# A change to a kernel

A Trainium2 kernel in Tile for eight cores. Each change is traced through the code before it is run; then its result is given, and at the end why.

## The reference

~~~python
import numpy as np
import jax
import jax.numpy as jnp
def _softmax(x, axis=-1):
    return jax.nn.softmax(x, axis=axis)
def _gelu(x):
    return jax.nn.gelu(x, approximate=True)
def _silu(x):
    return jax.nn.silu(x)
def _sigmoid(x):
    return jax.nn.sigmoid(x)
def _layernorm(x, axis=-1, eps=1e-05):
    m = jnp.mean(x, axis=axis, keepdims=True)
    v = jnp.var(x, axis=axis, keepdims=True)
    return (x - m) / jnp.sqrt(v + eps)
def _scatter_add(tgt, idx, src, axis=0):
    return tgt.at[idx].add(src)
def _segment_sum(src, seg, n):
    return jax.ops.segment_sum(src, seg, n)
kernel_name = 'mk_seq_preln_d1_jaxref_r8_8ba3ef'
def setup_float32(seed: int=0):
    np.random.seed(seed)
    _w = jnp.asarray
    def _L0_attn_setup():
        import jax, jax.numpy as jnp
        import numpy as np
        B, S, IN_DIM, D_MODEL, NUM_HEADS = (4, 256, 128, 128, 16)
        HEAD_DIM = D_MODEL // NUM_HEADS
        CAUSAL = True
        NEG = -9000000000000000.0
        def _xavier(key, shape):
            fan_out, fan_in = shape
            limit = (6.0 / (fan_in + fan_out)) ** 0.5
            return jax.random.uniform(key, shape, jnp.float32, -limit, limit)
        key = jax.random.key(0)
        ks = jax.random.split(key, 5)
        x = jax.random.normal(ks[0], (B, S, IN_DIM), jnp.float32)
        Wq = _xavier(ks[1], (D_MODEL, IN_DIM))
        Wk = _xavier(ks[2], (D_MODEL, IN_DIM))
        Wv = _xavier(ks[3], (D_MODEL, IN_DIM))
        Wo = _xavier(ks[4], (D_MODEL, D_MODEL))
        bq = jnp.zeros((D_MODEL,), jnp.float32)
        bk = jnp.zeros((D_MODEL,), jnp.float32)
        bv = jnp.zeros((D_MODEL,), jnp.float32)
        bo = jnp.zeros((D_MODEL,), jnp.float32)
        return {'x': x, 'Wq': Wq, 'bq': bq, 'Wk': Wk, 'bk': bk, 'Wv': Wv, 'bv': bv, 'Wo': Wo, 'bo': bo}
    _L0_attn_in = _L0_attn_setup()
    def _L0_ffn_setup():
        import jax, jax.numpy as jnp
        import numpy as np
        D_MODEL, FF_DIM = (128, 256)
        N_SHARED, N_ROUTED, TOP_K = (1, 8, 2)
        BATCH, SEQ = (2, 256)
        key = jax.random.key(0)
        ks = jax.random.split(key, 8)
        init = lambda k, shape: jax.random.normal(k, shape, jnp.float32) * 0.02
        x = jax.random.normal(ks[0], (BATCH, SEQ, D_MODEL), jnp.float32)
        Wg = init(ks[1], (D_MODEL, N_ROUTED))
        Ws1 = init(ks[2], (D_MODEL, FF_DIM))
        Ws3 = init(ks[3], (D_MODEL, FF_DIM))
        Ws2 = init(ks[4], (FF_DIM, D_MODEL))
        We1 = init(ks[5], (N_ROUTED, D_MODEL, FF_DIM))
        We3 = init(ks[6], (N_ROUTED, D_MODEL, FF_DIM))
        We2 = init(ks[7], (N_ROUTED, FF_DIM, D_MODEL))
        return {'x': x, 'Wg': Wg, 'Ws1': Ws1, 'Ws3': Ws3, 'Ws2': Ws2, 'We1': We1, 'We3': We3, 'We2': We2}
    _L0_ffn_in = _L0_ffn_setup()
    _d = {'L0_attn_x': _L0_attn_in['x'], 'L0_attn_Wq': _L0_attn_in['Wq'], 'L0_attn_bq': _L0_attn_in['bq'], 'L0_attn_Wk': _L0_attn_in['Wk'], 'L0_attn_bk': _L0_attn_in['bk'], 'L0_attn_Wv': _L0_attn_in['Wv'], 'L0_attn_bv': _L0_attn_in['bv'], 'L0_attn_Wo': _L0_attn_in['Wo'], 'L0_attn_bo': _L0_attn_in['bo'], 'L0_ffn_Wg': _L0_ffn_in['Wg'], 'L0_ffn_Ws1': _L0_ffn_in['Ws1'], 'L0_ffn_Ws3': _L0_ffn_in['Ws3'], 'L0_ffn_Ws2': _L0_ffn_in['Ws2'], 'L0_ffn_We1': _L0_ffn_in['We1'], 'L0_ffn_We3': _L0_ffn_in['We3'], 'L0_ffn_We2': _L0_ffn_in['We2']}
    _x0 = _d['L0_attn_x']
    _d['L0_attn_x'] = jax.random.normal(jax.random.fold_in(jax.random.key(0), 1), (4, 1024, 128), dtype=_x0.dtype)
    del _x0
    return _d
def reference_float32(L0_attn_x, L0_attn_Wq, L0_attn_bq, L0_attn_Wk, L0_attn_bk, L0_attn_Wv, L0_attn_bv, L0_attn_Wo, L0_attn_bo, L0_ffn_Wg, L0_ffn_Ws1, L0_ffn_Ws3, L0_ffn_Ws2, L0_ffn_We1, L0_ffn_We3, L0_ffn_We2):
    def _L0_attn_ref(x, Wq, bq, Wk, bk, Wv, bv, Wo, bo):
        import jax, jax.numpy as jnp
        import numpy as np
        B, S, IN_DIM, D_MODEL, NUM_HEADS = (4, 256, 128, 128, 16)
        HEAD_DIM = D_MODEL // NUM_HEADS
        CAUSAL = True
        NEG = -9000000000000000.0
        def _xavier(key, shape):
            fan_out, fan_in = shape
            limit = (6.0 / (fan_in + fan_out)) ** 0.5
            return jax.random.uniform(key, shape, jnp.float32, -limit, limit)
        batch, seq, _ = x.shape
        q = x @ Wq.T + bq
        k = x @ Wk.T + bk
        v = x @ Wv.T + bv
        def split(t):
            return t.reshape(batch, seq, NUM_HEADS, HEAD_DIM).transpose(0, 2, 1, 3)
        q, k, v = (split(q), split(k), split(v))
        scores = jnp.einsum('bhqd,bhkd->bhqk', q, k) / jnp.sqrt(jnp.float32(HEAD_DIM))
        if CAUSAL:
            mask = jnp.tril(jnp.ones((seq, seq), bool))
            scores = jnp.where(mask, scores, jnp.float32(NEG))
        attn = jax.nn.softmax(scores, axis=-1)
        out = jnp.einsum('bhqk,bhkd->bhqd', attn, v)
        out = out.transpose(0, 2, 1, 3).reshape(batch, seq, D_MODEL)
        return out @ Wo.T + bo
    def _L0_ffn_ref(x, Wg, Ws1, Ws3, Ws2, We1, We3, We2):
        import jax, jax.numpy as jnp
        import numpy as np
        D_MODEL, FF_DIM = (128, 256)
        N_SHARED, N_ROUTED, TOP_K = (1, 8, 2)
        BATCH, SEQ = (2, 256)
        B, S, d = x.shape
        E = Wg.shape[1]
        xf = x.reshape(-1, d)
        T = xf.shape[0]
        gates = jax.nn.sigmoid(xf @ Wg)
        vals, idx = jax.lax.top_k(gates, TOP_K)
        vals = vals / vals.sum(axis=-1, keepdims=True)
        w = jnp.zeros((T, E), x.dtype).at[jnp.arange(T)[:, None], idx].add(vals)
        shared = jax.nn.silu(xf @ Ws1) * (xf @ Ws3) @ Ws2
        h = jax.nn.silu(jnp.einsum('td,edf->tef', xf, We1)) * jnp.einsum('td,edf->tef', xf, We3)
        routed = jnp.einsum('tef,efd,te->td', h, We2, w)
        out = (shared + routed) / (N_SHARED + TOP_K)
        return out.reshape(B, S, d)
    x = L0_attn_x
    x = x + _L0_attn_ref(_layernorm(x, axis=-1), L0_attn_Wq, L0_attn_bq, L0_attn_Wk, L0_attn_bk, L0_attn_Wv, L0_attn_bv, L0_attn_Wo, L0_attn_bo)
    x = x + _L0_ffn_ref(_layernorm(x, axis=-1), L0_ffn_Wg, L0_ffn_Ws1, L0_ffn_Ws3, L0_ffn_Ws2, L0_ffn_We1, L0_ffn_We3, L0_ffn_We2)
    return x
_drawn_inputs = setup_float32
def setup_float32(seed=0):
    import zlib
    import numpy as np
    out = dict(_drawn_inputs(seed))
    spreads = {'L0_attn_bq': (0.0, 0.664),
     'L0_attn_bk': (0.0, 0.8),
     'L0_attn_bv': (0.0, 0.1),
     'L0_attn_bo': (0.0, 0.1)}
    factors = {'L0_ffn_Wg': 8.0,
     'L0_ffn_Ws1': 8.0,
     'L0_ffn_Ws3': 8.0,
     'L0_ffn_Ws2': 8.0,
     'L0_ffn_We1': 8.0,
     'L0_ffn_We3': 8.0,
     'L0_ffn_We2': 8.0}
    for name, (base, spread) in spreads.items():
        noise = np.random.default_rng([zlib.crc32(name.encode()), seed]).standard_normal(out[name].shape)
        drawn = base * np.exp(spread * noise) if base else spread * noise
        out[name] = jnp.asarray(drawn.astype(out[name].dtype))
    for name, factor in factors.items():
        out[name] = (out[name] * factor).astype(out[name].dtype)
    return out
def setup_inputs():
    return {k: jnp.asarray(v).astype(jnp.bfloat16) for k, v in setup_float32(0).items()}
def reference(**inputs):
    out = reference_float32(**{k: v.astype(jnp.float32) for k, v in inputs.items()})
    return jax.tree.map(lambda v: v.astype(jnp.bfloat16), out)
~~~

## The kernel

This version passes the check below.

~~~python
from contextlib import ExitStack
import ml_dtypes
import numpy as np
from concourse import bass, mybir
BF = mybir.dt.bfloat16
FH = mybir.dt.float16
F32 = mybir.dt.float32
ACT = mybir.ActivationFunctionType
ALU = mybir.AluOpType
ENG = mybir.EngineType
EPS = 1e-5
H, NS = 16, 4
MASKED = -60000.0
SCALE = 1.0 / float(np.sqrt(8.0))
def input_shard_spec():
    return {"L0_attn_x": (("core_a", "core_b"), None, None)}
def kernel(tc, ins, outs):
    nc = tc.nc
    out = outs[0]
    x = ins["L0_attn_x"]
    par = nc.gpsimd.partition_id() & 1
    par_pe = {}
    k = np.arange(128)[:, None]
    i = np.arange(64)[None, :]
    masks = np.stack([np.where(k <= 2 * i + p, 0.0, MASKED) for p in range(2)], 0).astype(np.float16)
    mask_d = nc.inline_tensor(masks, name="causal_masks")
    hm = np.zeros((128, H, 128), np.float16)
    for h in range(H):
        hm[8 * h : 8 * h + 8, h, :] = 1.0
    hm_d = nc.inline_tensor(hm, name="head_masks")
    eyes = np.stack([np.eye(128, dtype=ml_dtypes.bfloat16).view(np.float16), np.eye(128, dtype=np.float16)], 1)
    id_d = nc.inline_tensor(eyes, name="idents_bf_fh")
    sel = np.zeros((128, 8, 128), np.float16)
    for e in range(8):
        sel[e, e, :] = 1.0
    sel_d = nc.inline_tensor(sel, name="expert_sel")
    with ExitStack() as st:
        cp = st.enter_context(tc.sbuf_pool(name="const", bufs=1))
        wk = st.enter_context(tc.sbuf_pool(name="work", bufs=2))
        pp = st.enter_context(tc.sbuf_pool(name="probs", bufs=8))
        sm = st.enter_context(tc.sbuf_pool(name="small", bufs=4))
        psS = st.enter_context(tc.psum_pool(name="psS", bufs=3))
        psA = st.enter_context(tc.psum_pool(name="psA", bufs=1))
        tl = st.enter_context(tc.sbuf_pool(name="tail", bufs=8))
        x4 = st.enter_context(tc.sbuf_pool(name="x2", bufs=NS))
        x_sb = cp.tile([128, 8, 128], BF, name="x_sb")
        xv = x[0].rearrange("(s p) d -> p s d", p=128)
        idents = cp.tile([128, 2, 128], FH, name="idents")
        ident, idh = idents[:, 0, :].bitcast(BF), idents[:, 1, :]
        wraw = cp.tile([128, 4, 128], BF, name="wraw")
        bqk = cp.tile([128, 2], BF, name="bqk")
        hmask = cp.tile([128, H, 128], FH, name="hmask")
        bvo = cp.tile([128, 2, 128], BF, name="bvo")
        cmask = cp.tile([128, 64], FH, name="cmask")
        xq = cp.tile([128, NS, 128], BF, name="xq")
        wg = cp.tile([128, 8], BF, name="wg")
        esel = cp.tile([128, 8, 128], FH, name="esel")
        wgtw = [cp.tile([128, 128], FH, name=f"wgtw{j}") for j in range(NS)]
        w1 = cp.tile([128, 9, 256], BF, name="w1")
        w3 = cp.tile([128, 9, 256], BF, name="w3")
        w2 = cp.tile([128, 9, 2, 128], BF, name="w2")
        def attn_in(nm):
            return ins["L0_attn_" + nm]
        def ffn_in(nm):
            return ins["L0_ffn_" + nm]
        nc.sync.dma_start(out=x_sb[:, 0:2, :], in_=xv[:, 0:2, :])
        nc.scalar.dma_start(out=idents[:], in_=id_d[:, :, :])
        nc.sync.dma_start(out=wraw[:, 0, :], in_=attn_in("Wq")[:, :])
        nc.scalar.dma_start(out=wraw[:, 1, :], in_=attn_in("Wk")[:, :])
        nc.sync.dma_start(out=bqk[:, 0:1], in_=attn_in("bq")[:, None])
        nc.sync.dma_start(out=bqk[:, 1:2], in_=attn_in("bk")[:, None])
        nc.sync.dma_start(out=hmask[:, 0:8, :], in_=hm_d[:, 0:8, :])
        nc.gpsimd.dma_start(out=cmask[:], in_=mask_d[bass.ds(par, 1), :, :].rearrange("o k i -> (o k) i"))
        nc.sync.dma_start(out=x_sb[:, 2:4, :], in_=xv[:, 2:4, :])
        nc.sync.dma_start(out=wraw[:, 2, :], in_=attn_in("Wv")[:, :])
        nc.sync.dma_start(out=bvo[:, 0, :], in_=attn_in("bv")[None, :].to_broadcast([128, 128]))
        nc.sync.dma_start(out=hmask[:, 8:16, :], in_=hm_d[:, 8:16, :])
        nc.sync.dma_start(out=x_sb[:, 4:8, :], in_=xv[:, 4:8, :])
        nc.sync.dma_start(out=wraw[:, 3, :], in_=attn_in("Wo")[:, :])
        nc.sync.dma_start(out=bvo[:, 1, :], in_=attn_in("bo")[None, :].to_broadcast([128, 128]))
        nc.gpsimd.dma_start(
            out=xq[:], in_=x[0].rearrange("(j p t) d -> p j t d", p=128, t=2)[:, :, bass.ds(par, 1), :].rearrange("p j t d -> p j (t d)")
        )
        nc.sync.dma_start(out=wg[:], in_=ffn_in("Wg")[:, :])
        nc.sync.dma_start(out=esel[:], in_=sel_d[:, :, :])
        nc.sync.dma_start(out=w1[:, 8, :], in_=ffn_in("Ws1")[:, :])
        nc.sync.dma_start(out=w3[:, 8, :], in_=ffn_in("Ws3")[:, :])
        nc.sync.dma_start(out=w2[:, 8], in_=ffn_in("Ws2").rearrange("(c f) d -> f c d", f=128))
        nc.sync.dma_start(out=w1[:, 0:8, :], in_=ffn_in("We1").rearrange("e d f -> d e f"))
        nc.sync.dma_start(out=w3[:, 0:8, :], in_=ffn_in("We3").rearrange("e d f -> d e f"))
        for c in range(2):
            nc.sync.dma_start(out=w2[:, 0:8, c, :], in_=ffn_in("We2").rearrange("e (c f) d -> c f e d", f=128)[c])
        euler = cp.tile([128, 8], F32, name="euler")
        nhalf = cp.tile([128, 8], F32, name="nhalf")
        vaug = cp.tile([128, 8, H, 9], BF, name="vaug")
        bqkf = cp.tile([128, 2], F32, name="bqkf")
        idf = cp.tile([128, 128], F32, name="idf")
        wT = cp.tile([128, 3, 128], BF, name="wT")
        woT = cp.tile([128, 128], F32, name="woT")
        epst = cp.tile([128, 1], F32, name="epst")
        xn = cp.tile([128, 8, 128], FH, name="xn")
        xT = cp.tile([128, 8, 128], FH, name="xT")
        kT = cp.tile([128, 8, 128], FH, name="kT")
        qm = [cp.tile([128, H, 128], FH, name=f"qm{j}") for j in range(NS)]
        mv = cp.tile([128, 8, 2], F32, name="mv")
        rstd = cp.tile([128, 8], F32, name="rstd")
        xb = cp.tile([128, NS, 128], F32, name="xb")
        osb = [cp.tile([128, 128], BF, name=f"osb{j}") for j in range(NS)]
        every = [cp.tile([128, 8, 128], BF, name=f"every{j}") for j in range(NS)]
        xTq = xT[:].rearrange("p s t -> p (s t)").rearrange("p (j i t) -> p j i t", j=NS, t=2)
        sched = ExitStack()
        sched.enter_context(tc.manual_schedule(engines={ENG.PE, ENG.Activation, ENG.DVE, ENG.Pool}))
        qs = {}
        def bn(src, mvt):
            stt = sm.tile([128, 6], F32, name="bnst")
            nc.vector.bn_stats(stt[:], src)
            nc.vector.bn_aggr(mvt, stt[:])
        sts = {}
        def p_stats1(j):
            sts[j] = sm.tile([128, 2, 6], F32, name="bnst2")
            for n in range(2):
                nc.vector.bn_stats(sts[j][:, n, :], x_sb[:, 2 * j + n, :])
        def p_stats2(j):
            for n in range(2):
                nc.vector.bn_aggr(mv[:, 2 * j + n, :], sts[j][:, n, :])
        def p_stats(j):
            p_stats1(j)
            p_stats2(j)
        def p_rstd_pool(j):
            sl = slice(2 * j, 2 * j + 2)
            ve = sm.tile([128, 2], F32, name="ve")
            nc.vector.tensor_scalar_add(ve[:], mv[:, sl, 1], EPS)
            nc.gpsimd.tensor_tensor(rstd[:, sl], ve[:], nhalf[:, 0:2], ALU.pow)
        def p_xn(j, eng):
            for s in (2 * j, 2 * j + 1):
                eng.tensor_scalar(xn[:, s, :], x_sb[:, s, :], mv[:, s, 0:1], rstd[:, s : s + 1], ALU.subtract, ALU.mult)
        def p_slot():
            return psS.tile([128, 2, 512], F32, tag="S", name="pro")
        def p_xT_mm(j, slot=None):
            pt = (slot or p_slot())[:, 0, 0:128].bitcast(FH).rearrange("p (s t) -> p s t", s=2)
            for s in (2 * j, 2 * j + 1):
                nc.tensor.transpose(pt[:, s - 2 * j, :], xn[:, s, :], idh)
            return pt
        def p_xT_cp(j, pt):
            nc.vector.tensor_copy(xT[:, 2 * j : 2 * j + 2, :], pt)
        def p_qk_mm(j, slot=None):
            pk = (slot or p_slot())[:, 0, :]
            nc.tensor.matmul(pk[:, 0:128], wT[:, 0, :], xTq[:, j, :, bass.ds(par_pe[0], 1)], start=True, stop=True)
            nc.tensor.matmul(pk[:, 256:512], wT[:, 1, :], xT[:, 2 * j : 2 * j + 2, :], start=True, stop=True)
            return pk
        def p_qk_cp(j, pk):
            q = wk.tile([128, 128], FH, name="q")
            qs[j] = q
            nc.vector.tensor_scalar_add(q[:], pk[:, 0:128], bqkf[:, 0:1])
            kp = pk[:, 256:512].rearrange("p (s t) -> p s t", s=2)
            kt = kT[:, 2 * j : 2 * j + 2, :]
            if j < 2:
                nc.scalar.activation(kt, kp, ACT.Identity, bias=bqkf[:, 1:2])
            else:
                nc.vector.tensor_scalar_add(kt, kp, bqkf[:, 1:2])
        def p_qm(j, eng, h0, n):
            eng.tensor_tensor(qm[j][:, h0 : h0 + n, :], qs[j][:].unsqueeze(1).to_broadcast([128, n, 128]), hmask[:, h0 : h0 + n, :], ALU.mult)
        def p_v_mm(j, slot=None):
            pv_ = (slot or p_slot())[:, 1, 0:256].rearrange("p (s t) -> p s t", s=2)
            for s in (2 * j, 2 * j + 1):
                nc.tensor.matmul(pv_[:, s - 2 * j, :], xT[:, s, :], wT[:, 2, :], start=True, stop=True)
            return pv_
        def p_v_cp(j, pv_):
            for s in (2 * j, 2 * j + 1):
                nc.vector.tensor_tensor(
                    vaug[:, s, :, 0:8],
                    pv_[:, s - 2 * j, :].rearrange("p (h d) -> p h d", h=H),
                    bvo[:, 0, :].rearrange("p (h d) -> p h d", h=H),
                    ALU.add,
                )
        def p_wT_mm(n, slot=None):
            pw = (slot or p_slot())[:, 0, 256:320].bitcast(BF)
            nc.tensor.transpose(pw, wraw[:, n, :], ident)
            return pw
        def p_wT_cp(n, pw):
            nc.vector.tensor_copy(woT[:] if n == 3 else wT[:, n, :], pw)
        units = []
        for j in range(NS):
            order = [2 * j, 2 * j + 1] + list(range(2 * j))
            for kb in order:
                if kb == 2 * j + 1:
                    units.append((j, kb, list(range(16)), 64))
                else:
                    units.append((j, kb, list(range(8)), 0))
                    units.append((j, kb, list(range(8, 16)), 0))
        n_u = len(units)
        s_tiles, p_tiles, pv_t = {}, {}, {}
        last_of = {j: max(u for u in range(n_u) if units[u][0] == j) for j in range(NS)}
        pv_left = {j: sum(len(un[2]) for un in units if un[0] == j) for j in range(NS)}
        pv_first = {j: True for j in range(NS)}
        def e_qk(u):
            j, kb, heads, c0 = units[u]
            n = len(heads)
            s = psS.tile([128, 1024], F32, tag="S", name="S")
            s_tiles[u] = s
            for g in range(2):
                hs = heads[g * n // 2 : (g + 1) * n // 2]
                m = kb >= 2 * j
                nc.tensor.matmul(
                    s[:, 512 * g : 512 * (g + 1)], kT[:, kb, :], qm[j][:, hs[0] : hs[-1] + 1, c0:128], start=True, stop=not m
                )
                if m:
                    sv = s[:, 512 * g : 512 * (g + 1)].rearrange("p (h q) -> p h q", h=n // 2)[:, :, 0:64]
                    nc.tensor.matmul(sv, idh, cmask[:].unsqueeze(1).to_broadcast([128, n // 2, 64]), start=False, stop=True)
        def e_exp(u):
            j, kb, heads, c0 = units[u]
            n, w = len(heads), 128 - c0
            p = pp.tile([128, n, w], BF, tag="P", name="P")
            p_tiles[u] = p
            nc.scalar.activation(p[:], s_tiles.pop(u)[:].rearrange("p (h q) -> p h q", h=n), ACT.Exp, scale=SCALE)
        def e_pv(u):
            j, kb, heads, c0 = units[u]
            if j not in pv_t:
                pv_t[j] = psA.tile([128, H, 9], F32, tag="pv", name="pv")
            p = p_tiles.pop(u)
            for a, h in enumerate(heads):
                pv_left[j] -= 1
                nc.tensor.matmul(
                    pv_t[j][c0:128, h, :], p[:, a, :], vaug[:, kb, h, :], start=pv_first[j], stop=pv_left[j] == 0, skip_group_check=True
                )
                pv_first[j] = False
        x1s, x2Ts, ys = {}, {}, {}
        def misc(shape, dt, name, j=0):
            return psA.tile(shape, dt, tag="pv" if j == NS - 1 else "misc", name=name)
        attn = {}
        def normalise(j):
            pv = pv_t[j]
            rl = sm.tile([128, H], F32, name="rl")
            a = wk.tile([128, H, 8], F32, name="a")
            attn[j] = a
            return [
                lambda: nc.vector.reciprocal(rl[:], pv[:, :, 8]),
                lambda: nc.vector.tensor_tensor(a[:], pv[:, :, 0:8], rl[:].unsqueeze(2).to_broadcast([128, H, 8]), ALU.mult),
            ]
        def g_post(j):
            a = attn[j]
            yield []
            pt = misc([128, 128], F32, "pat", j)
            nc.tensor.transpose(pt[:], a[:].rearrange("p h d -> p (h d)"), idf[:])
            yield None
            aT = wk.tile([128, 128], F32, name="aT")
            yield [lambda: nc.vector.tensor_copy(aT[:], pt[:])]
            po = misc([128, 128], F32, "po", j)
            nc.tensor.matmul(po[:], aT[:], woT[:], start=True, stop=True)
            yield None
            x1 = tl.tile([128, 128], F32, tag="x1", name="x1")
            x1s[j] = x1
            mv2 = sm.tile([128, 2], F32, name="mv2")
            stt = sm.tile([128, 6], F32, name="bnst")
            ve = sm.tile([128, 1], F32, name="ve2")
            yield [
                lambda: nc.vector.tensor_tensor(x1[:], po[:], xb[:, j, :], ALU.add),
                lambda: nc.vector.bn_stats(stt[:], x1[:]),
                lambda: nc.vector.bn_aggr(mv2[:], stt[:]),
                lambda: nc.vector.tensor_scalar_add(ve[:], mv2[:, 1:2], EPS),
            ]
            r2 = sm.tile([128, 1], F32, name="r2")
            nc.gpsimd.tensor_tensor(r2[:], ve[:], nhalf[:, 0:1], ALU.pow)
            yield None
            xn2 = wk.tile([128, 128], FH, name="xn2")
            x2T = x4.tile([128, 9, 128], FH, tag="x2T", name="x2T")
            x2Ts[j] = x2T
            yield [lambda: nc.vector.tensor_scalar(xn2[:], x1[:], mv2[:, 0:1], r2[:], ALU.subtract, ALU.mult)]
            pt2 = misc([128, 128], FH, "pt2", j)
            nc.tensor.transpose(pt2[:], xn2[:], idh)
            yield None
            yield [lambda: nc.vector.tensor_copy(x2T[:, 8, :], pt2[:])]
            pg = misc([128, 8], F32, "pg", j)
            pgs[j] = pg
            nc.tensor.matmul(pg[:], x2T[:, 8, :], wg[:], start=True, stop=True)
            yield None
        pgs = {}
        def topk(ex, j):
            g1 = sm.tile([128, 8], F32, name="g1")
            g = sm.tile([128, 8], F32, name="g")
            m8 = sm.tile([128, 8], F32, name="m8")
            den = sm.tile([128, 1], F32, name="den")
            rest = sm.tile([128, 8], F32, name="rest")
            rden = sm.tile([128, 1], F32, name="rden")
            seln = sm.tile([128, 8], F32, name="seln")
            wgt = wgtw[j][:, 0:8]
            return wgt, [
                lambda: nc.vector.tensor_scalar_add(g1[:], ex[:], 1.0),
                lambda: nc.vector.reciprocal(g[:], g1[:]),
                lambda: nc.vector.max(m8[:], g[:]),
                lambda: nc.vector.memset(m8[:, 2:8], -1.0),
                lambda: nc.vector.tensor_tensor(den[:], m8[:, 0:1], m8[:, 1:2], ALU.add),
                lambda: nc.vector.match_replace(rest[:], m8[:], g[:], 0.0),
                lambda: nc.vector.reciprocal(rden[:], den[:]),
                lambda: nc.vector.tensor_tensor(seln[:], g[:], rest[:], ALU.subtract),
                lambda: nc.vector.tensor_scalar(wgt, seln[:], rden[:], None, ALU.mult),
            ]
        def g_route(j):
            lg = sm.tile([128, 8], F32, name="lg")
            yield [lambda: nc.vector.tensor_scalar(lg[:], pgs[j][:], -1.0, None, ALU.mult)]
            ex = sm.tile([128, 8], F32, name="ex")
            nc.gpsimd.tensor_tensor(ex[:], euler[:], lg[:], ALU.pow)
            yield None
            yield []
            yield None
            wgt, ops = topk(ex, j)
            yield ops
            pwt = misc([128, 128], FH, "pwt", j)
            nc.tensor.transpose(pwt[:], wgtw[j][:], idh)
            yield None
            wgT = sm.tile([128, 128], FH, name="wgT")
            yield [lambda: nc.vector.tensor_copy(wgT[:], pwt[:])]
            x2T = x2Ts[j]
            for c in range(2):
                pb = misc([128, 4, 128], F32, "pb", j)
                for e in range(4):
                    nc.tensor.matmul(pb[:, e, :], esel[:, 4 * c + e, :], wgT[:], start=True, stop=True)
                yield None
                yield [
                    lambda pb=pb, c=c: nc.vector.tensor_tensor(
                        x2T[:, 4 * c : 4 * c + 4, :], pb[:], x2T[:, 8, :].unsqueeze(1).to_broadcast([128, 4, 128]), ALU.mult
                    )
                ]
            yield None
        def mm_h(o, j, e):
            for f in range(2):
                nc.tensor.matmul(o[:, f, :], w1[:, e, 128 * f : 128 * f + 128], x2Ts[j][:, 8, :], start=True, stop=True)
        def mm_g(o, j, e):
            for f in range(2):
                nc.tensor.matmul(o[:, f, :], w3[:, e, 128 * f : 128 * f + 128], x2Ts[j][:, e, :], start=True, stop=True)
        def mm_y(j, b, e, first, last):
            for f in range(2):
                nc.tensor.matmul(ys[j][:], b[:, f, :], w2[:, e, f, :], start=first and f == 0, stop=last and f == 1)
        prods = {}
        def wide_h(s, j, es):
            for n, e in enumerate(es):
                mm_h(s[:, n], j, e)
        def wide_g(s, j, es):
            for n, e in enumerate(es):
                mm_g(s[:, n], j, e)
        def wide_silu(h, es):
            a = tl.tile([128, len(es), 2, 128], BF, tag="tsilu", name="tsilu")
            nc.scalar.activation(a[:], h[:, 0 : len(es)], ACT.Silu)
            return a
        def wide_prod(a, g, j, es, k):
            b = tl.tile([128, len(es), 2, 128], BF, tag="tprod", name="tprod")
            nc.vector.scalar_tensor_tensor(b[:], a[:], k, g[:, 0 : len(es)], ALU.mult, ALU.mult)
            for n, e in enumerate(es):
                prods[j, e] = b[:, n]
        JOBS = ((8,), (0, 1), (2, 3), (4, 5), (6, 7))
        def phase2():
            jobs = [(j, es) for j in range(NS) for es in JOBS]
            last = [g_slot_post(NS - 1)]
            def e_y(j, es):
                if es == JOBS[0]:
                    ys[j] = psA.tile([128, 128], F32, tag="misc", name="y")
                for e in es:
                    mm_y(j, prods[j, e], e, e == 8, e == 7)
                if es == JOBS[-1]:
                    nc.vector.scalar_tensor_tensor(osb[j][:], ys[j][:], 1.0 / 3.0, x1s[j][:], ALU.mult, ALU.add)
                    send(j)
            for op in normalise(NS - 1):
                op()
            while posts or last:
                for q, name in ((last, "last"), (posts, "posts")):
                    for op in pe_phase(name, q):
                        op()
            for j, es in jobs:
                s = psS.tile([128, 2, 2, 2, 128], F32, tag="S", name="hgw")
                wide_h(s[:, 0], j, es)
                wide_g(s[:, 1], j, es)
                a = wide_silu(s[:, 0], es)
                wide_prod(a, s[:, 1], j, es, 1.0)
                e_y(j, es)
        ov = out.rearrange("b (j p t) d -> j p b t d", j=NS, t=2)
        def send(j):
            inc = cc.remote_dma_broadcast_einops(every[j][:], osb[j][:], remote_sem=cc.sems[j], repeat="R p f -> S p R f")
            cc.wait_inc(cc.sems[j], inc, acquire=[every[j][:]])
            nc.sync.dma_start(out=ov[j], in_=every[j][:].rearrange("p (b t) d -> p b t d", t=2))
        cc = st.enter_context(tc.collective(replica_groups=[list(range(8))], shared_outs=[e[:] for e in every], sems=NS))
        warm = cp.tile([128, 512], FH, name="warm")
        nc.vector.memset(warm[:], 0.0)
        nc.vector.memset(epst[:], EPS)
        nc.gpsimd.memset(nhalf[:], -0.5)
        nc.gpsimd.memset(euler[:], float(np.e))
        for j in range(NS):
            nc.vector.memset(wgtw[j][:], 0.0)
        nc.gpsimd.tensor_copy(bqkf[:], bqk[:])
        wps = psA.tile([128, 512], F32, tag="misc", name="wps")
        def warm_up(n, w=512):
            for _ in range(n):
                nc.tensor.matmul(wps[:, 0:w], warm[:, 0:128], warm[:, 0:w], start=True, stop=True)
        warm_up(4)
        par_pe[0] = nc.tensor.partition_id() & 1
        warm_up(1)
        p_stats(0)
        sd = sm.tile([128, 2], F32, name="sd")
        nc.scalar.activation(sd[:], mv[:, 0:2, 1], ACT.Sqrt, bias=epst[:])
        nc.vector.reciprocal(rstd[:, 0:2], sd[:])
        pw = psS.tile([128, 2, 128], BF, tag="S", name="pwqk")
        for n in range(2):
            nc.tensor.transpose(pw[:, n, :], wraw[:, n, :], ident)
            warm_up(3, 128)
        nc.scalar.copy(wT[:, 0:2, :], pw[:])
        nc.scalar.preload_act_table(ACT.Exp)
        p_xn(0, nc.vector)
        pt = p_xT_mm(0)
        warm_up(4, 128)
        p_xT_cp(0, pt)
        p_stats1(1)
        pk = p_qk_mm(0)
        warm_up(4)
        p_qk_cp(0, pk)
        p_stats2(1)
        p_qm(0, nc.vector, 0, 4)
        p_qm(0, nc.vector, 4, 4)
        p_rstd_pool(1)
        nc.gpsimd.memset(vaug[:, :, :, 8:9], 1.0)
        nc.gpsimd.tensor_copy(idf[:], ident)
        e_qk(0)
        p_qm(0, nc.vector, 8, 8)
        e_qk(1)
        p_xn(1, nc.vector)
        pt = p_xT_mm(1)
        e_qk(2)
        p_xT_cp(1, pt)
        pk = p_qk_mm(1)
        pw = p_wT_mm(2)
        e_exp(0)
        e_exp(1)
        p_qk_cp(1, pk)
        p_qm(1, nc.vector, 0, 4)
        p_qm(1, nc.vector, 4, 4)
        e_qk(3)
        p_wT_cp(2, pw)
        p_qm(1, nc.vector, 8, 8)
        pvp = p_v_mm(0)
        e_qk(4)
        p_stats(2)
        p_rstd_pool(2)
        p_v_cp(0, pvp)
        p_xn(2, nc.vector)
        def g_prologue():
            yield []
            yield None
            yield []
            slot = p_slot()
            pt2 = p_xT_mm(2, slot)
            pw = p_wT_mm(3, slot)
            pvp1 = p_v_mm(1, slot)
            yield None
            nc.gpsimd.tensor_tensor(xb[:], xq[:], bvo[:, 1, :].unsqueeze(1).to_broadcast([128, NS, 128]), ALU.add)
            yield [lambda: p_xT_cp(2, pt2), lambda: p_wT_cp(3, pw), lambda: p_v_cp(1, pvp1)]
            slot = p_slot()
            pk2 = p_qk_mm(2, slot)
            pvp2 = p_v_mm(2, slot)
            yield None
            yield [lambda: p_qk_cp(2, pk2)] + [lambda g=g: p_qm(2, nc.gpsimd, g, 4) for g in range(0, H, 4)] + [
                lambda: p_v_cp(2, pvp2),
                lambda: p_stats(3),
                lambda: p_rstd_pool(3),
            ]
            yield None
            yield [lambda: p_xn(3, nc.vector)]
            pt3 = p_xT_mm(3)
            yield None
            yield [lambda: p_xT_cp(3, pt3)]
            slot = p_slot()
            pk3 = p_qk_mm(3, slot)
            pvp3 = p_v_mm(3, slot)
            yield None
            yield [lambda: p_qk_cp(3, pk3), lambda: p_v_cp(3, pvp3)]
            for g in range(0, H, 4):
                p_qm(3, nc.gpsimd, g, 4)
                yield None
                yield []
            yield None
        def g_slot_post(j):
            yield from g_post(j)
            yield from g_route(j)
        def resume(queue):
            while queue:
                r = next(queue[0], "end")
                if r != "end":
                    return r
                queue.pop(0)
            return None
        def weave(streams):
            streams = [list(x) for x in streams if x]
            while streams:
                for x in streams:
                    x.pop(0)()
                streams = [x for x in streams if x]
        pros, posts = [g_prologue()], []
        pend_pv, fin = [], []
        state = {"pros": "dve", "posts": "dve", "last": "dve"}
        def pe_phase(name, queue):
            if state[name] == "pe" and queue:
                resume(queue)
                state[name] = "dve"
                return []
            if queue:
                r = resume(queue)
                if queue:
                    state[name] = "pe"
                return r or []
            return []
        for u in range(n_u):
            if u > 1:
                e_exp(u)
            if 5 <= u + 2 < n_u:
                e_qk(u + 2)
            streams = [normalise(j) for j in fin]
            posts.extend(g_slot_post(j) for j in fin)
            fin = []
            post_ops = pe_phase("posts", posts)
            if state["posts"] == "dve" and posts:
                post_ops = pe_phase("posts", posts)
            weave([pe_phase("pros", pros)])
            weave([[f for x in streams for f in x]])
            weave([post_ops])
            fresh = any(w >= 0 and units[w][0] != units[u][0] for w in (u - 1, u - 2))
            pend_pv.append((u + (3 if fresh else 2 if u < 8 else 1), u))
            for dl, v in sorted(pend_pv):
                if dl <= u:
                    e_pv(v)
                    pend_pv.remove((dl, v))
                    if pv_left[units[v][0]] == 0 and units[v][0] < NS - 1:
                        fin.append(units[v][0])
        nc.scalar.preload_act_table_set("silu_and_others")
        for dl, v in sorted(pend_pv):
            e_pv(v)
        sched.close()
        phase2()
~~~

## The check

Each version is built for the chip and then run in the instruction-level simulator with its race detector on. The run must end, and the outputs must be finite and agree with the reference within bounds. A version can fail by a data race, a semaphore race, a deadlock, NaN or inf, wrong values, a read of memory that it has not written, or a refusal by the build. The simulator fills memory that was never written with NaN and refuses most reads of bytes that still belong to an earlier tile. Tile gives a tile its slot at its first write; tiles of one tag take their slots in the order in which the code first writes them, while other ready work may be reordered; a deadlock over slots is found when the kernel is built.

## Change 1, to the kernel above

~~~diff
--- before.py
+++ after.py
@@ -30,10 +30,6 @@
     hm_d = nc.inline_tensor(hm, name="head_masks")
     eyes = np.stack([np.eye(128, dtype=ml_dtypes.bfloat16).view(np.float16), np.eye(128, dtype=np.float16)], 1)
     id_d = nc.inline_tensor(eyes, name="idents_bf_fh")
-    sel = np.zeros((128, 8, 128), np.float16)
-    for e in range(8):
-        sel[e, e, :] = 1.0
-    sel_d = nc.inline_tensor(sel, name="expert_sel")
     with ExitStack() as st:
         cp = st.enter_context(tc.sbuf_pool(name="const", bufs=1))
         wk = st.enter_context(tc.sbuf_pool(name="work", bufs=2))
@@ -54,8 +50,6 @@
         cmask = cp.tile([128, 64], FH, name="cmask")
         xq = cp.tile([128, NS, 128], BF, name="xq")
         wg = cp.tile([128, 8], BF, name="wg")
-        esel = cp.tile([128, 8, 128], FH, name="esel")
-        wgtw = [cp.tile([128, 128], FH, name=f"wgtw{j}") for j in range(NS)]
         w1 = cp.tile([128, 9, 256], BF, name="w1")
         w3 = cp.tile([128, 9, 256], BF, name="w3")
         w2 = cp.tile([128, 9, 2, 128], BF, name="w2")
@@ -82,7 +76,6 @@
             out=xq[:], in_=x[0].rearrange("(j p t) d -> p j t d", p=128, t=2)[:, :, bass.ds(par, 1), :].rearrange("p j t d -> p j (t d)")
         )
         nc.sync.dma_start(out=wg[:], in_=ffn_in("Wg")[:, :])
-        nc.sync.dma_start(out=esel[:], in_=sel_d[:, :, :])
         nc.sync.dma_start(out=w1[:, 8, :], in_=ffn_in("Ws1")[:, :])
         nc.sync.dma_start(out=w3[:, 8, :], in_=ffn_in("Ws3")[:, :])
         nc.sync.dma_start(out=w2[:, 8], in_=ffn_in("Ws2").rearrange("(c f) d -> f c d", f=128))
@@ -90,8 +83,9 @@
         nc.sync.dma_start(out=w3[:, 0:8, :], in_=ffn_in("We3").rearrange("e d f -> d e f"))
         for c in range(2):
             nc.sync.dma_start(out=w2[:, 0:8, c, :], in_=ffn_in("We2").rearrange("e (c f) d -> c f e d", f=128)[c])
-        euler = cp.tile([128, 8], F32, name="euler")
         nhalf = cp.tile([128, 8], F32, name="nhalf")
+        inv_e = cp.tile([128, 8], F32, name="inv_e")
+        aall = cp.tile([128, NS, H, 8], F32, name="aall")
         vaug = cp.tile([128, 8, H, 9], BF, name="vaug")
         bqkf = cp.tile([128, 2], F32, name="bqkf")
         idf = cp.tile([128, 128], F32, name="idf")
@@ -109,7 +103,7 @@
         every = [cp.tile([128, 8, 128], BF, name=f"every{j}") for j in range(NS)]
         xTq = xT[:].rearrange("p s t -> p (s t)").rearrange("p (j i t) -> p j i t", j=NS, t=2)
         sched = ExitStack()
-        sched.enter_context(tc.manual_schedule(engines={ENG.PE, ENG.Activation, ENG.DVE, ENG.Pool}))
+        sched.enter_context(tc.manual_schedule(engines={ENG.Activation, ENG.DVE}))
         qs = {}
         def bn(src, mvt):
             stt = sm.tile([128, 6], F32, name="bnst")
@@ -225,102 +219,118 @@
                 )
                 pv_first[j] = False
         x1s, x2Ts, ys = {}, {}, {}
-        def misc(shape, dt, name, j=0):
-            return psA.tile(shape, dt, tag="pv" if j == NS - 1 else "misc", name=name)
-        attn = {}
         def normalise(j):
             pv = pv_t[j]
             rl = sm.tile([128, H], F32, name="rl")
-            a = wk.tile([128, H, 8], F32, name="a")
-            attn[j] = a
             return [
                 lambda: nc.vector.reciprocal(rl[:], pv[:, :, 8]),
-                lambda: nc.vector.tensor_tensor(a[:], pv[:, :, 0:8], rl[:].unsqueeze(2).to_broadcast([128, H, 8]), ALU.mult),
+                lambda: nc.vector.tensor_tensor(aall[:, j], pv[:, :, 0:8], rl[:].unsqueeze(2).to_broadcast([128, H, 8]), ALU.mult),
             ]
-        def g_post(j):
-            a = attn[j]
+        gates = {}
+        def e_gate(key):
+            pg, ex = gates.pop(key)
+            nc.scalar.activation(ex[:], pg[:], ACT.Exp, scale=-1.0)
+        def g_slot_post(js, tag, last):
+            n, j0 = len(js), js[0]
+            def bank(shape, dt, name):
+                return psA.tile(shape, dt, tag=tag, name=name)
+            def small(shape, name):
+                return sm.tile(shape, F32, name=name + str(n))
             yield []
-            pt = misc([128, 128], F32, "pat", j)
-            nc.tensor.transpose(pt[:], a[:].rearrange("p h d -> p (h d)"), idf[:])
-            yield None
-            aT = wk.tile([128, 128], F32, name="aT")
+            pt = bank([128, n, 128], F32, "pat")
+            for i in range(n):
+                nc.tensor.transpose(pt[:, i, :], aall[:, j0 + i].rearrange("p h d -> p (h d)"), idf[:])
+            yield None
+            aT = wk.tile([128, n, 128], F32, name=f"aT{n}")
             yield [lambda: nc.vector.tensor_copy(aT[:], pt[:])]
-            po = misc([128, 128], F32, "po", j)
-            nc.tensor.matmul(po[:], aT[:], woT[:], start=True, stop=True)
-            yield None
-            x1 = tl.tile([128, 128], F32, tag="x1", name="x1")
-            x1s[j] = x1
-            mv2 = sm.tile([128, 2], F32, name="mv2")
-            stt = sm.tile([128, 6], F32, name="bnst")
-            ve = sm.tile([128, 1], F32, name="ve2")
+            po = bank([128, n, 128], F32, "po")
+            for i in range(n):
+                nc.tensor.matmul(po[:, i, :], aT[:, i, :], woT[:], start=True, stop=True)
+            yield None
+            x1 = tl.tile([128, n, 128], F32, name=f"x1_{n}")
+            mv2 = small([128, n, 2], "mv2")
+            stt = small([128, n, 6], "bnst")
+            ve = small([128, n], "ve2")
+            for i in range(n):
+                x1s[j0 + i] = x1[:, i, :]
+            yield (
+                [lambda: nc.vector.tensor_tensor(x1[:], po[:], xb[:, j0 : j0 + n, :], ALU.add)]
+                + [lambda i=i: nc.vector.bn_stats(stt[:, i, :], x1[:, i, :]) for i in range(n)]
+                + [lambda i=i: nc.vector.bn_aggr(mv2[:, i, :], stt[:, i, :]) for i in range(n)]
+                + [lambda: nc.vector.tensor_scalar_add(ve[:], mv2[:, :, 1], EPS)]
+            )
+            r2 = small([128, n], "r2")
+            nc.gpsimd.tensor_tensor(r2[:], ve[:], nhalf[:, 0:n], ALU.pow)
+            yield None
+            xn2 = wk.tile([128, n, 128], FH, name=f"xn2_{n}")
             yield [
-                lambda: nc.vector.tensor_tensor(x1[:], po[:], xb[:, j, :], ALU.add),
-                lambda: nc.vector.bn_stats(stt[:], x1[:]),
-                lambda: nc.vector.bn_aggr(mv2[:], stt[:]),
-                lambda: nc.vector.tensor_scalar_add(ve[:], mv2[:, 1:2], EPS),
+                lambda i=i: nc.vector.tensor_scalar(
+                    xn2[:, i, :], x1[:, i, :], mv2[:, i, 0:1], r2[:, i : i + 1], ALU.subtract, ALU.mult
+                )
+                for i in range(n)
             ]
-            r2 = sm.tile([128, 1], F32, name="r2")
-            nc.gpsimd.tensor_tensor(r2[:], ve[:], nhalf[:, 0:1], ALU.pow)
-            yield None
-            xn2 = wk.tile([128, 128], FH, name="xn2")
-            x2T = x4.tile([128, 9, 128], FH, tag="x2T", name="x2T")
-            x2Ts[j] = x2T
-            yield [lambda: nc.vector.tensor_scalar(xn2[:], x1[:], mv2[:, 0:1], r2[:], ALU.subtract, ALU.mult)]
-            pt2 = misc([128, 128], FH, "pt2", j)
-            nc.tensor.transpose(pt2[:], xn2[:], idh)
-            yield None
-            yield [lambda: nc.vector.tensor_copy(x2T[:, 8, :], pt2[:])]
-            pg = misc([128, 8], F32, "pg", j)
-            pgs[j] = pg
-            nc.tensor.matmul(pg[:], x2T[:, 8, :], wg[:], start=True, stop=True)
-            yield None
-        pgs = {}
-        def topk(ex, j):
-            g1 = sm.tile([128, 8], F32, name="g1")
-            g = sm.tile([128, 8], F32, name="g")
-            m8 = sm.tile([128, 8], F32, name="m8")
-            den = sm.tile([128, 1], F32, name="den")
-            rest = sm.tile([128, 8], F32, name="rest")
-            rden = sm.tile([128, 1], F32, name="rden")
-            seln = sm.tile([128, 8], F32, name="seln")
-            wgt = wgtw[j][:, 0:8]
-            return wgt, [
-                lambda: nc.vector.tensor_scalar_add(g1[:], ex[:], 1.0),
-                lambda: nc.vector.reciprocal(g[:], g1[:]),
-                lambda: nc.vector.max(m8[:], g[:]),
-                lambda: nc.vector.memset(m8[:, 2:8], -1.0),
-                lambda: nc.vector.tensor_tensor(den[:], m8[:, 0:1], m8[:, 1:2], ALU.add),
-                lambda: nc.vector.match_replace(rest[:], m8[:], g[:], 0.0),
+            pt2 = bank([128, n, 128], FH, "pt2")
+            for i in range(n):
+                nc.tensor.transpose(pt2[:, i, :], xn2[:, i, :], idh)
+            yield None
+            x2T = x4.tile([128, n, 9, 128], FH, name=f"x2T{n}")
+            for i in range(n):
+                x2Ts[j0 + i] = x2T[:, i]
+            yield [lambda: nc.vector.tensor_copy(x2T[:, :, 8, :], pt2[:])]
+            pg = bank([128, n, 8], F32, "pg")
+            for i in range(n):
+                nc.tensor.matmul(pg[:, i, :], x2T[:, i, 8, :], wg[:], start=True, stop=True)
+            yield None
+            ex = small([128, n, 8], "ex")
+            m8 = small([128, n, 8], "m8")
+            rest = small([128, n, 8], "rest")
+            g = small([128, n, 8], "g")
+            keep = small([128, n, 8], "keep")
+            wu = small([128, n, 8], "wu")
+            den = small([128, n], "den")
+            rden = small([128, n], "rden")
+            wgt = small([128, n, 8], "wgt")
+            lg = small([128, n, 8], "lg")
+            first = [lambda: nc.vector.tensor_copy(lg[:], pg[:])]
+            if last:
+                first.append(lambda: nc.gpsimd.tensor_tensor(ex[:, 0], inv_e[:], lg[:, 0], ALU.pow))
+            else:
+                gates[tag] = (lg, ex)
+            first += [lambda i=i: nc.vector.max(m8[:, i, :], lg[:, i, :]) for i in range(n)]
+            first += [lambda: nc.vector.memset(m8[:, :, 2:8], 3.0e38)]
+            first += [lambda i=i: nc.vector.match_replace(rest[:, i, :], m8[:, i, :], lg[:, i, :], -3.0e38) for i in range(n)]
+            first += [lambda: nc.vector.tensor_tensor(keep[:], lg[:], rest[:], ALU.is_gt)]
+            yield first
+            yield None
+            ops = [
+                lambda: nc.vector.tensor_scalar_add(ex[:], ex[:], 1.0),
+                lambda: nc.vector.reciprocal(g[:], ex[:]),
+                lambda: nc.vector.tensor_tensor(wu[:], g[:], keep[:], ALU.mult),
+                lambda: nc.vector.tensor_reduce(den[:], wu[:], mybir.AxisListType.X, ALU.add),
                 lambda: nc.vector.reciprocal(rden[:], den[:]),
-                lambda: nc.vector.tensor_tensor(seln[:], g[:], rest[:], ALU.subtract),
-                lambda: nc.vector.tensor_scalar(wgt, seln[:], rden[:], None, ALU.mult),
+                lambda: nc.vector.tensor_tensor(wgt[:], wu[:], rden[:].unsqueeze(2).to_broadcast([128, n, 8]), ALU.mult),
             ]
-        def g_route(j):
-            lg = sm.tile([128, 8], F32, name="lg")
-            yield [lambda: nc.vector.tensor_scalar(lg[:], pgs[j][:], -1.0, None, ALU.mult)]
-            ex = sm.tile([128, 8], F32, name="ex")
-            nc.gpsimd.tensor_tensor(ex[:], euler[:], lg[:], ALU.pow)
-            yield None
-            yield []
-            yield None
-            wgt, ops = topk(ex, j)
-            yield ops
-            pwt = misc([128, 128], FH, "pwt", j)
-            nc.tensor.transpose(pwt[:], wgtw[j][:], idh)
-            yield None
-            wgT = sm.tile([128, 128], FH, name="wgT")
-            yield [lambda: nc.vector.tensor_copy(wgT[:], pwt[:])]
-            x2T = x2Ts[j]
-            for c in range(2):
-                pb = misc([128, 4, 128], F32, "pb", j)
-                for e in range(4):
-                    nc.tensor.matmul(pb[:, e, :], esel[:, 4 * c + e, :], wgT[:], start=True, stop=True)
+            eng = nc.vector if last else nc.gpsimd
+            xs = [wk.tile([128, 8, 128], FH, name=f"xs{i}") for i in range(n)]
+            def scaled(i, c):
+                es = slice(4 * c, 4 * c + 4)
+                eng.tensor_tensor(
+                    xs[i][:, es, :],
+                    xn2[:, i, :].unsqueeze(1).to_broadcast([128, 4, 128]),
+                    wgt[:, i, es].unsqueeze(2).to_broadcast([128, 4, 128]),
+                    ALU.mult,
+                )
+            yield ops + [lambda i=i, c=c: scaled(i, c) for i in range(n) for c in range(2)]
+            for i in range(n):
+                pt3 = bank([128, 8, 128], FH, "pt3")
+                for e in range(8):
+                    nc.tensor.transpose(pt3[:, e, :], xs[i][:, e, :], idh)
                 yield None
-                yield [
-                    lambda pb=pb, c=c: nc.vector.tensor_tensor(
-                        x2T[:, 4 * c : 4 * c + 4, :], pb[:], x2T[:, 8, :].unsqueeze(1).to_broadcast([128, 4, 128]), ALU.mult
-                    )
+                cps = [
+                    lambda i=i, pt3=pt3, c=c: nc.vector.tensor_copy(x2T[:, i, 4 * c : 4 * c + 4, :], pt3[:, 4 * c : 4 * c + 4, :])
+                    for c in range(2)
                 ]
+                yield cps
             yield None
         def mm_h(o, j, e):
             for f in range(2):
@@ -350,21 +360,26 @@
         JOBS = ((8,), (0, 1), (2, 3), (4, 5), (6, 7))
         def phase2():
             jobs = [(j, es) for j in range(NS) for es in JOBS]
-            last = [g_slot_post(NS - 1)]
             def e_y(j, es):
                 if es == JOBS[0]:
                     ys[j] = psA.tile([128, 128], F32, tag="misc", name="y")
                 for e in es:
                     mm_y(j, prods[j, e], e, e == 8, e == 7)
                 if es == JOBS[-1]:
-                    nc.vector.scalar_tensor_tensor(osb[j][:], ys[j][:], 1.0 / 3.0, x1s[j][:], ALU.mult, ALU.add)
+                    nc.vector.scalar_tensor_tensor(osb[j][:], ys[j][:], 1.0 / 3.0, x1s[j], ALU.mult, ALU.add)
                     send(j)
             for op in normalise(NS - 1):
                 op()
-            while posts or last:
-                for q, name in ((last, "last"), (posts, "posts")):
-                    for op in pe_phase(name, q):
-                        op()
+            for queue, phase in (([g_slot_post([NS - 1], "pv", True)], "dve"), (posts, state["posts"])):
+                while queue:
+                    if phase == "pe":
+                        resume(queue)
+                        for key in list(gates):
+                            e_gate(key)
+                    else:
+                        for op in resume(queue) or ():
+                            op()
+                    phase = "dve" if phase == "pe" else "pe"
             for j, es in jobs:
                 s = psS.tile([128, 2, 2, 2, 128], F32, tag="S", name="hgw")
                 wide_h(s[:, 0], j, es)
@@ -382,9 +397,7 @@
         nc.vector.memset(warm[:], 0.0)
         nc.vector.memset(epst[:], EPS)
         nc.gpsimd.memset(nhalf[:], -0.5)
-        nc.gpsimd.memset(euler[:], float(np.e))
-        for j in range(NS):
-            nc.vector.memset(wgtw[j][:], 0.0)
+        nc.gpsimd.memset(inv_e[:], float(np.exp(-1.0)))
         nc.gpsimd.tensor_copy(bqkf[:], bqk[:])
         wps = psA.tile([128, 512], F32, tag="misc", name="wps")
         def warm_up(n, w=512):
@@ -475,9 +488,6 @@
                 yield None
                 yield []
             yield None
-        def g_slot_post(j):
-            yield from g_post(j)
-            yield from g_route(j)
         def resume(queue):
             while queue:
                 r = next(queue[0], "end")
@@ -493,7 +503,7 @@
                 streams = [x for x in streams if x]
         pros, posts = [g_prologue()], []
         pend_pv, fin = [], []
-        state = {"pros": "dve", "posts": "dve", "last": "dve"}
+        state = {"pros": "dve", "posts": "dve"}
         def pe_phase(name, queue):
             if state[name] == "pe" and queue:
                 resume(queue)
@@ -508,10 +518,13 @@
         for u in range(n_u):
             if u > 1:
                 e_exp(u)
+            for key in list(gates):
+                e_gate(key)
             if 5 <= u + 2 < n_u:
                 e_qk(u + 2)
             streams = [normalise(j) for j in fin]
-            posts.extend(g_slot_post(j) for j in fin)
+            if NS - 2 in fin:
+                posts.append(g_slot_post(list(range(NS - 1)), "misc", False))
             fin = []
             post_ops = pe_phase("posts", posts)
             if state["posts"] == "dve" and posts:
~~~

### Trace

1. Hunks in order.
 - `sel`/`sel_d`, `esel`, `wgtw`, `euler`, their DMA and memsets: removed.
 - `inv_e` [128,8] F32 and `aall` [128,4,16,8] F32 (2048 B): added to bufs=1 pool `const`.
 - `manual_schedule` keeps only Activation and DVE; PE and Pool are now ordered by Tile.
 - `normalise` writes `aall[:, j]` instead of a rotating `a`.
 - `g_post`, `topk`, `g_route`, `misc`: replaced by `g_slot_post(js, tag, last)`, which handles slots 0,1,2 together on PSUM tag `misc` and slot 3 on tag `pv`. Gate weights now scale `xn2` before the transpose.
 - `gates`/`e_gate`: a new ACT Exp for the batch of three.
 - `phase2`: new drain loop; `x1s[j]` is now an AP.
 - Main loop: `e_gate` after `e_exp`; posts appended only when `NS - 2 in fin`.

2. Leftover names. `wgtw`, `esel`, `euler`, `attn`, `pgs` and `misc(` have no remaining users; `e_y` calls `psA.tile` directly with tag `misc`. `x1s[j]` is used without `[:]` in the `osb` line, and it holds `x1[:, i, :]`, [128,128]. `x2Ts[j]` is `x2T[:, i]`, [128,9,128], so `x2Ts[j][:, 8, :]` and `[:, e, :]` index correctly. `nhalf[:, 0:n]` has n=3 of 8 columns for slots 0,1,2 and n=1 for slot 3. Nothing dangles.

3. PSUM sizes. `psS` has 3 slots of 4096 B (6 banks), `psA` has tags `misc` and `pv` (2 banks): 8 in all. New tiles: `pat` and `po` 3*128*4 = 1536 B, `pt2` 768 B, `pg` 96 B, `pt3` 8*128*2 = 2048 B. Each fits in one bank. The fp16 transposes write runs of 128 elements at 256 B offsets, even and word-aligned, so the pairing rule of the Trainium skill's PSUM page places every element correctly. Each matmul or transpose in these tiles is complete by itself; clearing bits of the bank leaves the neighbours' data.

4. SBUF growth is large, so a total: `const` about 64.4 KB (`qm` 16384, `every` 8192, the expert weights 13824, `hmask` 4096, `aall` 2048 and the rest). `probs` is 8*2048 = 16384. `work`: `q` 512, `aT3` 3072, `aT1` 1024, `xn2_*` 2048, `xs0..2` 3*2*2048 = 12288, near 18.9 KB. `tail`: silu and prod 16384, `x1_3` 12288, `x1_1` 4096. `x2`: 4*6912 + 4*2304 = 36864. `small` is under about 10 KB. The sum is near 180 KB against about 213 KB usable. It fits with room.

5. Tag names. Do the tiles made inside `small` share one tag? The bufs=1 lists such as `qm{j}` show that `name` separates tiles. Names end in 3 or 1, so `bnst3`/`bnst1` miss the old `bnst2`, and `mv23`/`mv21` are fresh. `xs0` occurs once per call, twice in total, with bufs=2.

6. When do the posts run? Units per j: 3, 7, 11, 15, so n_u = 36 and j=2 ends at u=20. `e_pv(20)` is due at 21, so `fin=[2]` after u=21. At u=22 `normalise(2)` is woven and the generator yields `[]`. `aall` 0 and 1 were written in earlier trips; `aall` 2 at u=22; the first read is the `pat` transposes at u=23. Each trip then does one PE part and one DVE part:
 - u=23 `pat`/`aT`; u=24 `po`/`x1`; u=25 `r2`/`xn2`; u=26 `pt2`/copy; u=27 `pg`/`first`.
 - u=28 empty PE part, then `ops` and `scaled`; u=29,30,31 the three `pt3` with copies; u=32 ends.
 The queue is empty before `phase2`, so that drain loop only has slot 3 to do.

7. Is `e_gate` ahead of its operand? `gates[tag]` is set when the generator builds `first` at u=27; the same trip's `weave([post_ops])` writes `lg`. The call is at the top of u=28, after `e_exp(28)`, and writes `ex`; `ops` at u=28 reads `ex` after it in code. The dictionary entry holds `lg`, in SBUF, not PSUM. `pop` makes it single. ACT waits for DVE of u=27 and DVE of u=28 waits for ACT of u=28: no cycle. Exp is in the preloaded table, before the Silu set is loaded.

8. Slot 3. `first` issues the `lg` copy and then the Pool pow `inv_e ** lg` = exp(-lg) into `ex[:, 0]`, all eight columns. `gates` is not touched. `inv_e` is memset before the loop. `r2`'s Pool operand `ve` is written by the preceding DVE list. For slot 3 GpSimd touches only SBUF: `ve`, `nhalf`, `r2`, `inv_e`, `lg`, `ex`. In the drain the phase starts at "dve" with the empty yield, then alternates, matching the yields.

9. Routing mathematics. `max` gives eight sorted logits; columns 2:8 become 3.0e38, which no logit equals; `match_replace` puts -3.0e38 at the two largest; `lg > rest` is 1 only there. Sigmoid is monotone and logits here have spread near 2, so no saturation ties. `wu = g*keep`, `den` = sum of eight with six zeros, `wgt = wu/den`. This equals top-2 renormalised. All constants are finite in fp32.

10. Scaling. Before: x2T[e] = x2T[8] times w broadcast across partitions. Now `xs[t,e,:] = xn2[t,:]*wgt[t,e]`, transposed, which is the same product; fp16 rounding is now done before the transpose. `cps` copies e=0..3 and 4..7, so all eight are written, and index 8 comes from `pt2`. `pt3=pt3` binds the tile per loop trip. `mm_g` for shared e=8 reads index 8, as needed. Values agree to fp16 rounding.

11. PE now free to be reordered: can a `pv` matmul overtake the one with `start=True`? Such an overtaker would have its bits cleared later and be overwritten. For j=1 unit order is kb=2 heads 0-7 (start), kb=2 heads 8-15, kb=3, kb=0, kb=1. Matmuls of kb=0 write the same `pv` bytes as kb=2 for the same head, so they stay behind it; kb=2 heads 8-15 need the same `vaug[:, 2]` and a later `P` from in-order ACT. For j=3 `e_pv(23)` precedes `e_pv(22)`, but heads 8-15 of unit 23 need `P` 23, two exps after `P` 21. Same-tensor bank tracking also keeps queue order between two TensorE instructions. The first matmul stays first. In `e_qk`, the mask matmul overlaps its predecessor's bytes, so it too is ordered.

12. Slot deadlock from mixed scheduling: tiles of one tag are first written in code order, and ACT and DVE follow code order. A deadlock would need an earlier tile's last access, read or write, to come at or after a later tile's first write in code. Tag `misc`: `wps`, `pat` (read u=23), `po` (24), `pt2`, `pg`, then `pt3` three times, each copied in the trip that writes it; then `y`. Tag `pv`: `pv_t[3]` is first written at u=24, after `normalise(2)` at u=22; slot 3's tiles follow `normalise(3)`. Tag `S` has unchanged code order. The earliest unissued instruction can always go.

13. PE register `par_pe[0]` is now created on a Tile-ordered engine. The Pool copy `par` already lives outside the manual block and feeds auto-scheduled DMAs, so this use has a working counterpart. Its exact edge is not printed.

14. Operand legality. `tensor_reduce(den, wu, AxisListType.X, ALU.add)` reduces [128,n,8] to [128,n] in fp32; the positional order is not shown by any printed line, a small risk. `tensor_tensor` inputs have at most one PSUM operand. `pow` operands on Pool are fp32 [128,3] or [128,8]. The Pool multiply mixes fp16 and fp32 inputs with broadcasts; the Trainium skill does not say that this is barred, and `xb` already mixes bf16 inputs with an fp32 output. All DVE operands start at partition 0, so no quadrant mismatch arises.

15. Weighing. No fault was reached. The riskiest new access is ACT's read of `lg` and write of `ex` in `e_gate`, closed by `weave([post_ops])` preceding the next trip's loop over `gates`. The next is freeing PE around the single `start=True` of `pv`, closed by same-tensor bank tracking, which keeps queue order between two TensorE instructions. The forecast is a pass, with residual doubt on the reduce's argument order and on automatic PE order.

Verdict before the run: it passes the check (chance of passing: 82 in 100).

### Result

The version passed the check.

## Why change 1 passed

A near version gave wrong values:

~~~text
AssertionError: relative error 1.421124e-01 > 2e-2
assert 0.1421124406288221 < 0.02
~~~

From that version to this one:

~~~diff
--- before.py
+++ after.py
@@ -85,5 +85,5 @@
             nc.sync.dma_start(out=w2[:, 0:8, c, :], in_=ffn_in("We2").rearrange("e (c f) d -> c f e d", f=128)[c])
         nhalf = cp.tile([128, 8], F32, name="nhalf")
-        euler = cp.tile([128, 8], F32, name="euler")
+        inv_e = cp.tile([128, 8], F32, name="inv_e")
         aall = cp.tile([128, NS, H, 8], F32, name="aall")
         vaug = cp.tile([128, 8, H, 9], BF, name="vaug")
@@ -294,5 +294,5 @@
             first = [lambda: nc.vector.tensor_copy(lg[:], pg[:])]
             if last:
-                first.append(lambda: nc.gpsimd.tensor_tensor(ex[:, 0], euler[:], lg[:, 0], ALU.pow))
+                first.append(lambda: nc.gpsimd.tensor_tensor(ex[:, 0], inv_e[:], lg[:, 0], ALU.pow))
             else:
                 gates[tag] = (lg, ex)
@@ -398,5 +398,5 @@
         nc.vector.memset(epst[:], EPS)
         nc.gpsimd.memset(nhalf[:], -0.5)
-        nc.gpsimd.memset(euler[:], float(np.e))
+        nc.gpsimd.memset(inv_e[:], float(np.exp(-1.0)))
         nc.gpsimd.tensor_copy(bqkf[:], bqk[:])
         wps = psA.tile([128, 512], F32, tag="misc", name="wps")
~~~

The easiest break was the sign of slot 3's gate. The kernel before the change negated first, `nc.vector.tensor_scalar(lg[:], pgs[j][:], -1.0, None, ALU.mult)`, so `euler ** lg` was exp(-logit). Change 1 leaves `lg` un-negated (`tensor_copy(lg[:], pg[:])`), because `max` and `match_replace` must rank the logits themselves. The minus sign therefore has to sit elsewhere: in `scale=-1.0` in `e_gate` for slots 0 to 2, and in the base for slot 3, where `inv_e`, filled with `float(np.exp(-1.0))`, raised to `lg` is exp(-lg). Adding 1 and taking the reciprocal then gives the reference's sigmoid.

The near version kept `euler[:]`, filled with `float(np.e)`, beside the un-negated `lg`. Slot 3 then got 1/(1+exp(lg)), the sigmoid of the negated logit. `keep` comes from `lg`, so the right two experts were still chosen, but their normalised weights were wrong and finite. The batch of three goes through `e_gate` and is untouched by the differing lines. The message, a relative error of 0.142 against 0.02 with no NaN or race, fits wrong weights in one slot of four; the split per slot was not run. The deciding rule is algebra from the code and the reference.

On a chip. No chip run of this version is shown, and a pass in the simulator leaves that open.

The trace in hindsight. The forecast was right. Step 8 decided it: "`inv_e ** lg` = exp(-lg)", with step 9 closing the selection. Step 14 is false in "`pow` operands on Pool are fp32 [128,3] or [128,8]": slot 3 has n=1, so its `ve`, `nhalf[:, 0:n]` and `r2` are [128,1]. The other counts recompute: 3+7+11+15 = 36 units, post work in trips 22 to 32, eight PSUM banks. The result settles step 14's doubt about the reduce's arguments and the mixed-dtype Pool multiply for build and simulator. Steps 5, 11 and 13 leaned partly on unseen builder behaviour: tag naming, PE order and the register's edge. Step 15 ranked the `e_gate` order and the PE order as riskiest and did not name the base of the power.

To carry over. When a change drops a negation so that one buffer can serve both ranking and an exponential, follow the sign down every path that reads the buffer, here `scale=-1.0` on one and the base of `ALU.pow` on the other.
